# A change to a kernel

A Trainium2 kernel in raw Bass. Each change is traced through the code before it is run; then its result is given, and at the end why.

## The inputs

The reference program's inputs, by name, type and shape:

~~~text
x: float32 [8, 512, 256]
ctx_1024: float32 [8, 512, 256]
mask_SxS2_bk0: bool [512, 512]
L0_xattn_Wq: float32 [256, 256]
L0_xattn_Wk: float32 [256, 256]
L0_xattn_Wv: float32 [256, 256]
L0_xattn_Wo: float32 [256, 256]
L0_xattn_W_bias: float32 [512, 512]
L0_ffn_Ws: float32 [256, 8]
L0_ffn_bs: float32 [8]
L0_ffn_W1: float32 [8, 256, 1024]
L0_ffn_b1: float32 [8, 1024]
L0_ffn_W2: float32 [8, 1024, 256]
L0_ffn_b2: float32 [8, 256]
L1_xattn_Wq: float32 [256, 256]
L1_xattn_Wk: float32 [256, 256]
L1_xattn_Wv: float32 [256, 256]
L1_xattn_Wo: float32 [256, 256]
L1_ffn_Wq: float32 [256, 256]
L1_ffn_bq: float32 [256]
L1_ffn_Wk: float32 [256, 256]
L1_ffn_bk: float32 [256]
L1_ffn_Wv: float32 [256, 256]
L1_ffn_bv: float32 [256]
L1_ffn_Wo: float32 [256, 256]
L1_ffn_bo: float32 [256]
L1_ffn_ln1_g: float32 [256]
L1_ffn_ln1_b: float32 [256]
L1_ffn_ln2_g: float32 [256]
L1_ffn_ln2_b: float32 [256]
L1_ffn_gate_w: float32 [256, 8]
L1_ffn_gate_b: float32 [8]
L1_ffn_W1: float32 [8, 256, 1024]
L1_ffn_b1: float32 [8, 1024]
L1_ffn_W2: float32 [8, 1024, 256]
L1_ffn_b2: float32 [8, 256]
~~~

## The kernel

This version passes the check below. Parts that the changes do not touch are left out, as marked.

~~~python
from contextlib import ExitStack
import concourse.bass as bass
from concourse import mybir
F32 = mybir.dt.float32
BF16 = mybir.dt.bfloat16
U32 = mybir.dt.uint32
U8 = mybir.dt.uint8
ALU = mybir.AluOpType
ACT = mybir.ActivationFunctionType
AX = mybir.AxisListType
P = 128
B, S, D = 8, 512, 256
N = B * S
NC = N // P
CB = S // P
DC = D // P
E, F = 8, 1024
FC = F // P
H, HD = 16, 16
HG = 4
NG = H // HG
HC = H // DC
# ... lines 23 to 25 left out
TILE = TILES_OF["L1"]
# ... lines 27 to 33 left out
STEPS = 3
Q_TERMS = (0, 0, 1, 1, 0, 2)
K_TERMS = (0, 1, 0, 1, 2, 0)
KR = 16 * len(Q_TERMS)
def past(n):
    return n + 1
# ... lines 40 to 42 left out
    def sb(self, name, shape, dt=F32):
        return self.ctx.enter_context(self.nc.sbuf_tensor(f"{self.tag}_{name}", shape, dt))
    def ps(self, name, shape, dt=F32):
        return self.ctx.enter_context(self.nc.psum_tensor(f"{self.tag}_{name}", shape, dt))
    def sem(self, name):
        self.sems.append(self.ctx.enter_context(self.nc.semaphore(f"{self.tag}_{name}")))
        return self.sems[-1]
# ... lines 50 to 57 left out
def alone(eng):
    eng.nop(nofuse=True)
class Chain:
    def __init__(self, eng, sem, base=0):
        self.eng, self.sem, self.base, self.n = eng, sem, base, 0
    def __call__(self, ins):
        ins.then_inc(self.sem, 1)
        self.n += 1
        self.eng.wait_ge(self.sem, past(self.base + self.n))
        if not isinstance(self.base, int):
            alone(self.eng)
    def mark(self, ins):
        ins.then_inc(self.sem, 1)
        self.n += 1
    def await_last(self):
        self.eng.wait_ge(self.sem, past(self.base + self.n))
        alone(self.eng)
def aft_keys(nc, G, a):
    with ExitStack() as ctx:
        st = Stage(nc, ctx, "aft")
        G["aft_sems"] = st.sems
        ctxT = st.sb("ctxT", [P, DC, N])
        wk, wv = st.sb("wk", [P, DC, D]), st.sb("wv", [P, DC, D])
        keys = st.sb("keys", [P, DC, B, S])
# ... lines 82 to 94 left out
        def project(pe, w, b, slot):
            for o in range(DC):
                for m in range(DC):
                    mm = pe.matmul(bank[slot][o][:], w[:, m, o * P:(o + 1) * P], ctxT[:, m, bass.ds(b * S, S)],
                                   start=m == 0, stop=m == DC - 1)
            return mm
# ... lines 101 to 120 left out
            def _(pe):
                for half in range(2):
                    pe.wait_ge(ctx_in[half], past(16 if half else 32))
                    with pe.Fori(half * HALF // 2, (half + 1) * HALF // 2) as pair:
                        for slot in range(2):
                            pe.wait_ge(keys_saved, past((pair * 2 + max(slot - 1, 0)) * DC))
                            alone(pe)
                            project(pe, wk, pair * 2 + slot, slot).then_inc(keys_ps, 1)
                pe.wait_ge(wv_in, past(16))
                pe.wait_ge(keys_saved, past(B * DC))
                with pe.Fori(0, B // 2) as pair:
                    for slot in range(2):
                        pe.wait_ge(summed, past((pair * 2 + max(slot - 1, 0)) * DC))
                        alone(pe)
                        project(pe, wv, pair * 2 + slot, slot).then_inc(vals_ps, 1)
            @block.scalar
            def _(act):
                with act.Fori(0, B // 2) as pair:
                    for slot in range(2):
                        b = pair * 2 + slot
                        act.wait_ge(keys_ps, past(b + 1))
                        for o in range(DC):
                            act.copy(keys[:, o, b, :], bank[slot][o][:]).then_inc(keys_saved, 1)
                with act.Fori(0, B) as b:
                    act.wait_ge(diff_ready, past(b + 1))
                    act.wait_ge(summed, past(b * DC))
                    for o in range(DC):
                        act.activation(ex[:, o, :], diff[:, o, :], ACT.Exp,
                                       accum_out=den[:, o:o + 1]).then_inc(ex_ready, 1)
# ... lines 150 to 206 left out
        ins = dve.bn_stats(stats[:, t, :], src(t))
    chain(ins)
    for t in range(CB):
        ins = dve.bn_aggr(mv[:, t, :], stats[:, t, :])
# ... lines 211 to 217 left out
        ins = dve.tensor_scalar(dst(t), src(t), mv[:, t, 0:1], rstd[:, t:t + 1], ALU.subtract, ALU.mult)
# ... lines 219 to 234 left out
def aft_tokens(nc, G, a):
    with ExitStack() as ctx:
        st = Stage(nc, ctx, "tok")
        G["tok_sems"] = st.sems
        wq, wo, ws = st.sb("wq", [P, DC, D]), st.sb("wo", [P, DC, D]), st.sb("ws", [P, DC, E])
# ... lines 240 to 242 left out
        xn, xnT, yT = st.sb("xn", [P, CB, D]), st.sb("xnT", [P, DC, S]), st.sb("yT", [P, DC, S])
# ... lines 244 to 265 left out
        with nc.Block() as block:
# ... lines 267 to 293 left out
            def _(pe):
                def step(i, parts):
# ... lines 296 to 314 left out
                    if "mix" in parts:
# ... lines 316 to 318 left out
                        for t in range(CB):
                            for m in range(DC):
                                mm = pe.matmul(po[t // 2][:, t % 2 * D:(t % 2 + 1) * D], yT[:, m, t * P:(t + 1) * P],
                                               wo[:, m, :], start=m == 0, stop=m == DC - 1)
                        mm.then_inc(s["out_ps"], 1)
                    if "route" in parts:
# ... lines 325 to 327 left out
                        for t in range(CB):
                            pe.matmul(pl[:, t * E:(t + 1) * E], G["ones"][0:1, :], bs[:], start=True, stop=False)
                            for m in range(DC):
                                mm = pe.matmul(pl[:, t * E:(t + 1) * E], fxT[:, m, t * P:(t + 1) * P], ws[:, m, :],
# ... lines 332 to 362 left out
            def _(pool):
                def step(i, parts):
                    if "norm" in parts:
                        b = i + 1
                        pool.wait_ge(s["stats_ready"], past(b + 1))
                        norm_rstd(pool, G, Chain(pool, s["pchain"], b), mv[0], rstd[0]).then_inc(s["rstd_ready"], 1)
                    if "mix" in parts:
                        b = i - 1
                        pool.wait_ge(s["fstats_ready"], past(b + 1))
                        norm_rstd(pool, G, Chain(pool, s["fpchain"], b), mv[1], rstd[1]).then_inc(s["frstd_ready"], 1)
                pool.memset(zero[:], 0.0).then_inc(s["zeroed"], 1)
                run(pool, step)
            @block.vector
            def _(dve):
# ... lines 377 to 379 left out
                def step(i, parts):
# ... lines 381 to 387 left out
                    if "norm" in parts:
# ... lines 389 to 392 left out
                        dve.wait_ge(s["rstd_ready"], past(bn + 1))
# ... lines 394 to 423 left out
def in_front_dve(dve, chain, rank, scan, keep, pin, pall):
# ... lines 425 to 431 stand in the diff
        cand, took = st.sb("cand", [P, STEPS, E], U32), st.sb("took", [P, STEPS, E])
# ... lines 433 to 435 left out
        reach, cnt, need = st.sb("reach", [P, STEPS, E]), st.sb("cnt", [P, E]), st.sb("need", [P, E])
# ... lines 437 to 444 stand in the diff
        with nc.Block() as block:
            @block.sync
# ... lines 447 to 452 stand in the diff
                chain(dve.memset(low[:], 0))
# ... lines 454 to 459 left out
                with dve.Fori(0, ROUNDS) as i:
                    c = Chain(dve, vchain, i * VPER + INIT)
                    shape = [P, STEPS, E]
# ... lines 463 to 482 left out
                dve.wait_ge(totalled, past(ROUNDS + 1))
# ... lines 484 to 489 left out
                dve.wait_ge(counted, past(ROUNDS + 2))
                dve.wait_ge(totalled, past(ROUNDS + 2))
                in_front_dve(dve, chain, rank, scan, keep, pin, pall)
                chain(dve.scalar_tensor_tensor(out=rv, in0=rv, scalar=1.0, in1=more[:], op0=ALU.add, op1=ALU.mult))
                chain(dve.tensor_scalar(G["place"][:], rank[:], -1.0, None, ALU.add))
# ... lines 495 to 510 stand in the diff
        n_all, I32 = sets * per, mybir.dt.int32
        whole, high, low = (st.sb(n, [P, n_all], I32) for n in ("whole", "high", "low"))
        highf, lowf = st.sb("highf", [P, n_all]), st.sb("lowf", [P, n_all])
        dt = BF16 if cut else F32
        token_parts, weight_parts = (2, 3) if cut else (1, 1)
        parts = token_parts + weight_parts
# ... lines 517 to 527 left out
        vchain, built, summed = (st.sem(n) for n in ("vchain", "built", "summed"))
        INIT, VPER = 7 + (8 if cut else 0), 2 * slabs
        lane = G["lane"]
        with nc.Block() as block:
            @block.sync
            def _(sp):
                st.set_semaphores(sp)
                if cut:
                    st.retire(sp, G["tok_sems"])
# ... lines 537 to 592 left out
            def _(pe):
                with pe.Fori(0, sets) as r:
                    for s in range(slabs):
                        pe.wait_ge(built, past((r * slabs + s + 1) * parts))
                        alone(pe)
                        for i in range(SLAB):
                            mm = pe.matmul(pt[:, bass.ds(r * parts * cols, parts * cols)], hot_low[s % 2][:, i, :],
                                           scaled[s % 2][:, i, :, :].rearrange("p k c -> p (k c)"),
                                           start=s == 0 and i == 0, stop=s == slabs - 1 and i == SLAB - 1)
                        mm.then_inc(summed, 1)
def experts(nc, G, a, tag, gelu):
    rows, sums, tiles, size = G["rows" + tag[1]], G["sum" + tag[1]], TILES[tag], TILES_OF[tag]
    TC = size // P
    with ExitStack() as ctx:
        st = Stage(nc, ctx, "ex" + tag)
# ... lines 608 to 631 left out
        with nc.Block() as block:
# ... lines 633 to 697 left out
            def _(pe):
# ... lines 699 to 705 left out
                def tile(t, slot, pair):
                    pe.wait_ge(w1_in[slot], past((pair + 1) * 32))
                    pe.wait_ge(xgT_ready, past(t + 1))
                    for f in range(FC):
                        pe.wait_ge(hid_ready, past(t * FC + max(f - 1, 0)))
                        for m in range(DC):
                            mm = pe.matmul(ph[f % 2][:], w1[slot][:, m, f * P:(f + 1) * P], xgT[:, m, :],
# ... lines 713 to 717 left out
                    for c in range(TC):
                        pe.wait_ge(ys_ready, past(t * TC + max(c - 1, 0)))
                        for f in range(FC):
                            mm = pe.matmul(po[c % 2][:], hid[:, f, c * P:(c + 1) * P], w2[slot][:, f, :],
# ... lines 722 to 725 left out
            def _(act):
                def tile(t, slot, pair):
                    act.wait_ge(out_ps, past(t * TC))
                    for f in range(FC):
                        act.wait_ge(hid_ps, past(t * FC + f + 1))
                        act.activation(hid[:, f, :], ph[f % 2][:], gelu, bias=b1[slot][:, f:f + 1]).then_inc(hid_ready, 1)
                run(act, tile)
# ... lines 733 to 763 left out
ROUND = CB * HG
QUADS = ROUND // HG
# ... lines 766 to 771 stand in the diff
    return PIECES.get(name[0], 1) if name[:3] != "neg" else 1
def job_table(self_, first, last):
# ... lines 774 to 793 stand in the diff
        return (b - 1) * len(self.names[False, False][bank]) + (
            len(self.BEFORE[bank]) + len(self.names[True, False][bank]))
    def index(self, bank, b, first, last, name):
        return self.base(bank, b) + self.names[first, last][bank].index(name)
    def behind(self, bank):
        return self.base(bank, B - 1) + len(self.names[False, True][bank])
# ... lines 800 to 813 stand in the diff
        prob = [st.sb(f"prob{i}", [P, S]) for i in range(PROBS)]
        outT, rec = st.sb("outT", [P, S]), st.sb("rec", [P, CB, HG])
        att, attT = st.sb("att", [P, CB, D]), st.sb("attT", [P, DC, S])
        pm = [st.ps(f"pm{i}", [P, S]) for i in range(TOPS)]
        ps = [st.ps(f"ps{i}", [P, S]) for i in range(2)]
# ... lines 819 to 823 left out
        if self_:
# ... lines 825 to 834 left out
            uT = st.sb("uT", [P, DC, S])
# ... lines 836 to 850 stand in the diff
            return max(k for k in range(PER) if k % TOPS == i) + 1 - PER
# ... lines 852 to 869 left out
        with nc.Block() as block:
            @block.sync
            def _(sp):
                st.set_semaphores(sp)
                def load_x(here, name):
                    sp.dma_start(X[:, here, :], G["sum0"][0][0:N, :].rearrange("(c p) d -> p c d", p=P)[:, here, :]
# ... lines 876 to 882 stand in the diff
                        sp.dma_start(dst[:], a[f"{tag}_{name}"]).then_inc(s["loaded"], 16)
                    with nc.allow_non_contiguous_dma(reason="256 single values, once"):
                        sp.dma_start(bv[:], a[f"{tag}_bv"].rearrange("o (m p) -> p (o m)", p=P)
                                     ).then_inc(s["loaded"], 16)
# ... lines 887 to 899 stand in the diff
                def negatives(b, par, g, index):
                    sp.wait_ge(s["free_d"], past(index + 1))
                    sp.dma_start(stack["q"][par][KR:KR + 3, g * HG:(g + 1) * HG, :], negT[:]).then_inc(s["neg_in"], 16)
                def store_rows(b):
                    sp.wait_ge(s["u_ready"], past(b + 1))
# ... lines 905 to 912 stand in the diff
                    negatives(0, 0, 0, 0)
# ... lines 914 to 925 stand in the diff
                    if self_ and not first:
                        store_rows(b - 1)
                    if not last:
                        fill(b + 1, 1 - par, 1)
                        negatives(b + 1, 1 - par, 0, job_index("d", b, "neg0+"))
# ... lines 931 to 936 left out
            def _(pe):
# ... lines 938 to 941 left out
                def project(w, x_, o, pieces):
                    for m in pieces:
                        mm = pe.matmul(pj["a"][:], w[:, m, o * P:(o + 1) * P], x_[:, m, :],
                                       start=m == 0, stop=m == DC - 1)
                    return mm
                def by_token(bank, xT_, w, half, pieces):
                    for i in pieces:
                        t, out = half * 2 + i, pj[bank][:, i * D:(i + 1) * D]
                        for m in range(DC):
                            mm = pe.matmul(out, xT_[:, m, t * P:(t + 1) * P], w[:, m, :],
                                           start=m == 0, stop=m == DC - 1)
                    return mm
                def job(b, bank, name, index, piece=None):
                    pieces = range(2) if piece is None else (piece,)
                    kind, i = name[:-1] if name[-1] in "+-" else name, 0
                    kind, i = (kind, 0) if kind == "logits" else (kind[:-1], int(kind[-1]))
                    if 0 in pieces and not (isinstance(index, int) and index == 0):
                        pe.wait_ge(s["free_" + bank], past(index))
                    if kind == "turn":
# ... lines 961 to 971 stand in the diff
                            ins = pe.transpose(pj["d"][:].bitcast(BF16)[0:3 * HG, t * P:(t + 1) * P],
                                               neg3[:, t, :, :].rearrange("p k h -> p (k h)"), G["identb"][:])
                    elif kind == "out":
                        pe.wait_ge(s["o_saved"], past(b * NG + i + 1))
# ... lines 976 to 992 left out
                def max_step(b, par, g, n):
                    i = g * ROUND + n
                    h, t = g * HG + n % HG, n // HG
# ... lines 996 to 1009 stand in the diff
                        pe.wait_ge(s["p_ready"], past(b * PER + i - 1))
                    mm = pe.matmul(ps[i % 2][:], stack["k"][par][0:KR + 3, h, kc * P:(kc + 1) * P],
                                   stack["q"][par][0:KR + 3, h, :], start=True, stop=self_)
                    if not self_:
                        mm = pe.matmul(ps[i % 2][:], G["identb"][:], G["bias"][1][:, kc, :], start=False, stop=True)
                    mm.then_inc(s["s_ps"], 1)
# ... lines 1016 to 1021 stand in the diff
                    elif kc == 0:
                        pe.wait_ge(s["o_saved"], past(b * NG + g))
                    for j in range(HG):
                        h = g * HG + j
                        mm = pe.matmul(po[j * 32:j * 32 + 32, :], vals[par][:, kc, h * VW:h * VW + 32],
                                       prob[(i + j) % PROBS][:], start=kc == 0, stop=kc == CB - 1)
                    mm.then_inc(s["pv_done"], 1)
                def before():
                    pe.wait_ge(s["loaded"], past(16 * LOADS))
                    if self_:
                        pe.wait_ge(s["spread"], past(1))
                        for m in range(DC):
# ... lines 1034 to 1040 stand in the diff
                    job(0, "d", "neg0+", 0)
                    for n in range(ROUND):
                        max_step(0, 0, 1, n)
                def batch(b, par):
                    first, last = first_last(b)
                    pe.wait_ge(s["free_a"], past(J.base("a", b)))
                    for g in range(NG):
                        for n in range(ROUND):
                            for bank, name, piece in jobs_at(b, g * ROUND + n):
# ... lines 1050 to 1052 left out
                                if piece == 0 and name == "logits-":
                                    pe.wait_ge(s["free_a"], past(job_index("a", b, "u1-") + 1))
# ... lines 1055 to 1067 left out
                def behind():
# ... lines 1069 to 1074 left out
                    pe.wait_ge(s["free_a"], past(na + 2))
                    job(B - 1, "d", "y0-", nd + 1)
                    job(B - 1, "d", "y1-", nd + 2)
                    if self_:
                        job(B - 1, "a", "u0-", na + 2)
                        job(B - 1, "a", "u1-", na + 3)
                        pe.wait_ge(s["free_a"], past(na + 4))
# ... lines 1082 to 1084 left out
            def _(act):
                def job(b, par, name, index):
                    kind, i = name[:-2], int(name[-2])
                    act.wait_ge(s["job_a"], past(index + 1))
                    if kind == "turn":
# ... lines 1090 to 1096 stand in the diff
                        else:
                            ins = act.copy(full[kind][:, i, :], pj["a"][:])
                    elif kind == "v":
                        if isinstance(b, int) and b < 2 and i == 0:
                            act.wait_ge(s["cleared"], past(3 * b + 3))
# ... lines 1102 to 1107 left out
                    ins.then_inc(s["free_a"], 1)
                def save_group(b, g):
                    act.wait_ge(s["pv_done"], past(b * NG * QUADS + (g + 1) * QUADS))
                    act.copy(outT[:], po[:]).then_inc(s["o_saved"], 1)
                def router_exp(b):
                    act.wait_ge(s["shift_ready"], past(b + 1))
                    act.activation(wide[1][:], wide[0][:], ACT.Exp).then_inc(s["rexp_ready"], 1)
# ... lines 1115 to 1121 stand in the diff
                    for g in range(NG):
                        for n in range(ROUND):
                            i = g * ROUND + n
                            if n == LAG - HG and (g or not first):
                                pb, pg = (b, g - 1) if g else (b - 1, NG - 1)
# ... lines 1127 to 1131 left out
                            act.wait_ge(s["s_ps"], past(b * PER + i + 1))
                            if n % HG == 0 and not (isinstance(b, int) and b == 0 and i < PROBS):
                                act.wait_ge(s["pv_done"], past(b * NG * QUADS + i // HG - 1))
                            act.activation(prob[i % PROBS][:], ps[i % 2][:], ACT.Exp, scale=SCALE).then_inc(s["p_ready"], 1)
# ... lines 1136 to 1145 left out
            @block.gpsimd
# ... lines 1147 to 1159 stand in the diff
                        chain(pool.tensor_copy(mid, x_))
                        pool.tensor_tensor(lo, x_, mid, ALU.subtract).then_inc(s[f"cut{o}"], 1)
                def index_a(b, name):
                    first = isinstance(b, int) and b == 1
                    return J.index("a", b - 1, first, False, name)
                def norm(b):
                    pool.wait_ge(s["stats_ready"], past(b + 1))
                    norm_rstd(pool, G, chain, mv, rstd).then_inc(s["rstd_ready"], 1)
                def keep(b, par):
# ... lines 1169 to 1171 left out
                    alone(pool)
# ... lines 1173 to 1180 stand in the diff
                    pool.memset(heads(vals[i])[:, :, :, HD:HD + 1], 1.0).then_inc(s["cleared"], 1)
                    pool.wait_ge(s["cleared"], past(3 * i + 3))
# ... lines 1183 to 1185 left out
                def add_y(b, par):
# ... lines 1187 to 1189 left out
                    if not (isinstance(b, int) and b == 0):
                        pool.wait_ge(s["rows_stored"], past(b * 16))
                        alone(pool)
                    pool.tensor_tensor(u2[:], yn[:], ukept[par][:], ALU.add).then_inc(s["u_ready"], 1)
                    pool.wait_ge(s["u_ready"], past(b + 1))
                    alone(pool)
# ... lines 1196 to 1210 stand in the diff
                        chain.base, chain.n = (b - 1) * PPER + start[0], 0
                    elif last:
                        chain.base, chain.n = start[0] + (B - 2) * PPER, 0
                    if not last:
# ... lines 1215 to 1234 left out
            def _(dve):
                chain = Chain(dve, s["vchain"])
                def norm_chunk(b, t):
                    if not self_ and isinstance(b, int) and t == 0:
                        dve.wait_ge(s["x_rest" if b else "x_first"], past(16))
# ... lines 1240 to 1246 left out
                def apply_chunk(b, t):
                    if t == 0:
                        dve.wait_ge(s["rstd_ready"], past(b + 1))
                        dve.wait_ge(s["stats_ready"], past(b + 1))
                        if not (isinstance(b, int) and b == 0):
                            dve.wait_ge(s["job_a"], past(J.base("a", b - 1)))
# ... lines 1253 to 1286 left out
                def job(b, name, index):
                    kind, i = (name[:-1], 0) if name == "logits-" else (name.rstrip("+-")[:-1], int(name.rstrip("+-")[-1]))
# ... lines 1289 to 1425 left out
        st = Stage(nc, ctx, "top")
        tiles = TILES["L1"]
        ahead, tie = st.sb("ahead", [P, NC, E, E]), st.sb("tie", [P, NC, E, E])
        rank, chosen, at, got = (st.sb(n, [P, E, NC]) for n in ("rank", "chosen", "at", "got"))
        front, scan, keep = (st.sb(n, [P, E * NC]) for n in ("front", "scan", "keep"))
        full = st.sb("full", [P, E, N // TILE])
        steps, size, first, last = (st.sb(n, [P, w]) for n, w in
                                    (("steps", N // TILE), ("size", E), ("first", E), ("last", E)))
# ... lines 1434 to 1443 left out
            def _(sp):
                st.set_semaphores(sp)
            @block.tensor
            def _(pe):
                pe.wait_ge(flagged, past(1))
                in_front_pe(pe, G, pin, pall, chosen[:].rearrange("p e c -> p (e c)")).then_inc(counted, 1)
# ... lines 1450 to 1483 left out
def finish(nc, G, a, out):
    with ExitStack() as ctx:
        st = Stage(nc, ctx, "fin")
# ... lines 1487 to 1491 left out
        gain_in, chunked, stats_ready, pchain, rstd_ready, normed, gained_v, gained_p, ready, stored = (
# ... lines 1493 to 1499 left out
        with nc.Block() as block:
            @block.sync
            def _(sp):
                st.set_semaphores(sp)
                for b in range(B):
                    sp.dma_start(batch(Y, b), batch(G["sum1"][0][0:N, :].rearrange("(c p) d -> p c d", p=P), b)
                                 ).then_inc(y_in[b], 16)
                    if b == 0:
                        sp.dma_start(gain[:], a["L1_ln2_g"].broadcast_to([P, D])).then_inc(gain_in, 16)
                for b in range(B):
                    sp.wait_ge(ready, past(b + 1))
                    sp.dma_start(batch(out.rearrange("b (c p) d -> p (b c) d", p=P), b), batch(X, b)
                                 ).then_inc(stored, 16)
                sp.wait_ge(stored, past(16 * B))
            @block.gpsimd
            def _(pool):
                chain = Chain(pool, pchain)
                def rstds(b):
                    here = slice(b * CB, (b + 1) * CB)
                    pool.wait_ge(stats_ready, past(b + 1))
                    chain(pool.tensor_scalar(rstd[:, here], mv[:, here, 1], EPS, None, ALU.add))
                    chain(pool.tensor_tensor(rstd[:, here], rstd[:, here], G["mhalf"][:, 0:CB], ALU.pow))
                    chain(pool.tensor_tensor(nbias[:, here], mv[:, here, 0], rstd[:, here], ALU.mult))
                    pool.tensor_scalar(nbias[:, here], nbias[:, here], -1.0, None, ALU.mult).then_inc(rstd_ready, 1)
                pool.wait_ge(gain_in, past(16))
                for b in range(B):
                    rstds(b)
                    if b % 2:
                        pool.wait_ge(normed, past(b))
                        gain_mult(pool, b - 1).then_inc(gained_p, 1)
            @block.scalar
            def _(act):
                for b in range(B):
                    act.wait_ge(y_in[b], past(16))
                    act.wait_ge(rstd_ready, past(b + 1))
                    for c in range(b * CB, (b + 1) * CB):
                        ins = act.activation(Y[:, c, :], Y[:, c, :], ACT.Identity, bias=nbias[:, c:c + 1],
                                             scale=rstd[:, c:c + 1])
                    ins.then_inc(normed, 1)
# ... lines 1539 to 1563 left out
                    write(b)
def build(nc, a, out):
# ... lines 1566 to 1573 stand in the diff
            "ones": sb("ones", [P, P]), "mhalf": sb("mhalf", [P, CB]), "lower": sb("lower", [P, E, E]),
            "lane": sb("lane", [P, P]), "token1": sb("token1", [P, NC]), "spare1": sb("spare1", [P, 1]),
            "bias": [sb(f"bias{i}", [P, CB, S], BF16) for i in range(2)],
            "ratio": sb("ratio", [P, DC, B]), "prob": sb("prob", [P, NC, E]),
            "place": sb("place", [P, E * NC]), "weight": sb("weight", [P, E * NC]),
            "row": sb("row", [P, COLS], U32), "roww": sb("roww", [P, COLS]),
# ... lines 1580 to 1589 stand in the diff
        attention(nc, G, a, "L1", True)
# ... lines 1591 to 1632 left out
~~~

## The check

Each version is built for the chip and then run in the instruction-level simulator with its race detector on. The run must end, and the outputs must be finite and agree with the reference within bounds. A version can fail by a data race, a semaphore race, a deadlock, NaN or inf, wrong values, a read of memory that it has not written, or a refusal by the build. The simulator fills memory that was never written with NaN and refuses most reads of bytes that still belong to an earlier tile.

## Change 1, to the kernel above

~~~diff
--- before.py
+++ after.py
@@ -425,7 +425,9 @@
     chain(dve.tensor_tensor_scan(scan[:], keep[:], pall[:, 0:E * NC], 0.0, ALU.mult, ALU.add))
     chain(dve.tensor_tensor(rank[:], scan[:], pall[:, 0:E * NC], ALU.subtract))
     chain(dve.tensor_tensor(rank[:], rank[:], pin[:, 0:E * NC], ALU.add))
-def expert_choice(nc, G):
+def value_heads(t):
+    return t[:, :, 0:H * VW].rearrange("p c (h w) -> p c h w", w=VW)
+def expert_choice(nc, G, a):
     with ExitStack() as ctx:
         st = Stage(nc, ctx, "pick")
         low, gained = st.sb("low", [P, E], U32), st.sb("gained", [P, E], U32)
@@ -437,8 +439,18 @@
         unit = st.sb("unit", [P, 1], U32)
         keep, rank, scan = (st.sb(n, [P, E * NC]) for n in ("keep", "rank", "scan"))
         ptot, pin, pall = st.ps("ptot", [P, S]), st.ps("pin", [P, S]), st.ps("pall", [P, S])
+        wk, wv = st.sb("wk", [P, DC, D]), st.sb("wv", [P, DC, D])
+        src = [st.sb(f"src{i}", [P, DC, S]) for i in range(2)]
+        kf = [st.sb(f"kf{i}", [P, DC, S]) for i in range(2)]
+        kparts = [[st.sb(f"k{i}{k}", [P, DC, S], BF16) for k in range(3)] for i in range(2)]
+        vals = [st.sb(f"vals{i}", [P, CB, VROW]) for i in range(2)]
+        pk, pv = ([st.ps(f"{n}{i}", [P, S]) for i in range(2)] for n in ("pk", "pv"))
         vchain, counted, totalled = (st.sem(n) for n in ("vchain", "counted", "totalled"))
+        w_in, k_ps, k_saved, v_ps, v_saved, kchain, k_cut, framed = (st.sem(n) for n in (
+            "w_in", "k_ps", "k_saved", "v_ps", "v_saved", "kchain", "k_cut", "framed"))
+        src_in, k_out, v_out = ([st.sem(f"{n}{i}") for i in range(2)] for n in ("src_in", "k_out", "v_out"))
         prob = G["prob"][:].rearrange("p c e -> p e c")
+        KOUT = len(K_TERMS) * 16
         def wide(t):
             return t.unsqueeze(2).broadcast_to([P, E, NC])
         VPER, INIT, ROUNDS = 7, 4 + STEPS, BITS // 2
@@ -447,6 +459,60 @@
             def _(sp):
                 st.set_semaphores(sp)
                 st.retire(sp, G["aft_sems"])
+                def load_source(b):
+                    sp.dma_start(src[b % 2][:], a["ctxT"].rearrange("(c p) n -> p c n", p=P)[:, :, b * S:(b + 1) * S]
+                                 ).then_inc(src_in[b % 2], 16)
+                sp.dma_start(wk[:], a["L1x_Wk"].rearrange("(c p) n -> p c n", p=P)).then_inc(w_in, 16)
+                load_source(0)
+                sp.dma_start(wv[:], a["L1x_Wv"].rearrange("(c p) n -> p c n", p=P)).then_inc(w_in, 16)
+                load_source(1)
+                for b in range(B):
+                    sp.wait_ge(k_cut, past((b + 1) * DC))
+                    for k, part in enumerate(K_TERMS):
+                        sp.dma_start(
+                            G["kstack"][b, :, k].rearrange("o d h s -> (d h) o s"), kparts[b % 2][part][:]
+                        ).then_inc(k_out[b % 2], 16)
+                    sp.wait_ge(v_saved, past((b + 1) * 2))
+                    sp.dma_start(G["values"][b], vals[b % 2][:]).then_inc(v_out[b % 2], 16)
+                    if b + 2 < B:
+                        sp.wait_ge(v_ps, past((b + 1) * 2))
+                        load_source(b + 2)
+                for i in range(2):
+                    sp.wait_ge(k_out[i], past(B // 2 * KOUT))
+                    sp.wait_ge(v_out[i], past(B // 2 * 16))
+            @block.scalar
+            def _(act):
+                for b in range(B):
+                    for o in range(DC):
+                        act.wait_ge(k_ps, past(b * DC + o + 1))
+                        if b >= 2:
+                            act.wait_ge(k_cut, past((b - 1) * DC))
+                        act.copy(kf[b % 2][:, o, :], pk[o][:]).then_inc(k_saved, 1)
+                    for i in range(2):
+                        act.wait_ge(v_ps, past(b * 2 + i + 1))
+                        if b < 2:
+                            act.wait_ge(framed, past(2 * (b + 1)))
+                        else:
+                            act.wait_ge(v_out[b % 2], past(b // 2 * 16))
+                        act.copy(value_heads(vals[b % 2])[:, 2 * i:2 * i + 2, :, 0:HD],
+                                 pv[i][:].rearrange("p (t h d) -> p t h d", t=2, h=H)).then_inc(v_saved, 1)
+            @block.gpsimd
+            def _(pool):
+                chain = Chain(pool, kchain)
+                for i in range(2):
+                    pool.memset(vals[i][:], 0.0).then_inc(framed, 1)
+                    pool.wait_ge(framed, past(2 * i + 1))
+                    pool.memset(value_heads(vals[i])[:, :, :, HD:HD + 1], 1.0).then_inc(framed, 1)
+                for b in range(B):
+                    for o in range(DC):
+                        x_, (hi, mid, lo) = kf[b % 2][:, o, :], (p[:, o, :] for p in kparts[b % 2])
+                        pool.wait_ge(k_saved, past(b * DC + o + 1))
+                        if b >= 2:
+                            pool.wait_ge(k_out[b % 2], past(b // 2 * KOUT))
+                        chain(pool.tensor_copy(hi, x_))
+                        chain(pool.tensor_tensor(x_, x_, hi, ALU.subtract))
+                        chain(pool.tensor_copy(mid, x_))
+                        pool.tensor_tensor(lo, x_, mid, ALU.subtract).then_inc(k_cut, 1)
             @block.vector
             def _(dve):
                 chain = Chain(dve, vchain)
@@ -495,16 +561,39 @@
                 chain(dve.tensor_copy(G["weight"][:].rearrange("p (e c) -> p e c", c=NC), prob))
             @block.tensor
             def _(pe):
-                with pe.Fori(0, ROUNDS) as i:
+                def keys(b):
+                    pe.wait_ge(src_in[b % 2], past((b // 2 + 1) * 16))
+                    if b == 0:
+                        pe.wait_ge(w_in, past(32))
+                    for o in range(DC):
+                        if b:
+                            pe.wait_ge(k_saved, past((b - 1) * DC + o + 1))
+                        for m in range(DC):
+                            mm = pe.matmul(pk[o][:], wk[:, m, o * P:(o + 1) * P], src[b % 2][:, m, :],
+                                           start=m == 0, stop=m == DC - 1)
+                        mm.then_inc(k_ps, 1)
+                def values(b):
+                    for i in range(2):
+                        if b:
+                            pe.wait_ge(v_saved, past((b - 1) * 2 + i + 1))
+                        for t in range(2):
+                            for m in range(DC):
+                                mm = pe.matmul(pv[i][:, t * D:(t + 1) * D],
+                                               src[b % 2][:, m, (2 * i + t) * P:(2 * i + t + 1) * P], wv[:, m, :],
+                                               start=m == 0, stop=m == DC - 1)
+                        mm.then_inc(v_ps, 1)
+                for i in range(ROUNDS):
                     pe.wait_ge(counted, past(i + 1))
                     pe.matmul(ptot[:, 0:STEPS * E], G["ones"][:], reach[:].rearrange("p k e -> p (k e)"),
                               start=True, stop=True).then_inc(totalled, 1)
+                    (values if i % 2 else keys)(i // 2)
                 pe.wait_ge(counted, past(ROUNDS + 1))
                 eq = equal[:].rearrange("p e c -> p (e c)")
                 in_front_pe(pe, G, pin, pall, eq)
                 pe.matmul(ptot[:, 0:E], G["ones"][:], cnt[:], start=True, stop=True).then_inc(totalled, 1)
                 pe.wait_ge(counted, past(ROUNDS + 2))
                 in_front_pe(pe, G, pin, pall, more[:].rearrange("p e c -> p (e c)")).then_inc(totalled, 1)
+                values(B - 1)
 def lists(nc, G, tag, sets, per, cols, cut):
     with ExitStack() as ctx:
         st = Stage(nc, ctx, "li" + tag)
@@ -766,6 +855,7 @@
 PROBS = 2 * HG
 LAG = HG + 2
 VW = HD + 1
+VROW = H * VW + 32 - VW
 TOPS = 3
 PIECES = {"k": 2, "q": 2, "v": 2, "y": 2, "l": 2}
 def job_pieces(name):
@@ -774,20 +864,25 @@
     jobs = [(7, "d", "neg1"), (23, "d", "neg2"), (39, "d", "neg3"),
             (20, "d", "out0"), (36, "d", "out1"), (52, "d", "out2")]
     if not last:
-        jobs += [(11, "a", "turn0+"), (13, "a", "turn1+"), (15, "a", "k0+"), (18, "a", "q0+"),
-                 (21, "a", "k1+"), (24, "a", "q1+"), (27, "a", "v0+"), (30, "a", "v1+"), (55, "d", "neg0+")]
+        jobs += [(11, "a", "turn0+"), (13, "a", "turn1+"), (55, "d", "neg0+")]
+    if not last and self_:
+        jobs += [(15, "a", "k0+"), (18, "a", "q0+"), (21, "a", "k1+"), (24, "a", "q1+"), (27, "a", "v0+"), (30, "a", "v1+")]
+    elif not last:
+        jobs += [(15, "a", "q0+"), (18, "a", "q1+")]
     if not first:
         jobs += [(4, "d", "out3-"), (7, "a", "att0-"), (9, "a", "att1-"), (11, "d", "y0-"), (14, "d", "y1-")]
         if self_:
             jobs += [(47, "a", "u0-"), (50, "a", "u1-"), (57, "d", "logits-")]
     return sorted(jobs)
 class Jobs:
-    BEFORE = {"a": ["turn0+", "turn1+", "k0+", "q0+", "k1+", "q1+", "v0+", "v1+"], "d": ["neg0+"]}
+    OWN = ["turn0+", "turn1+", "k0+", "q0+", "k1+", "q1+", "v0+", "v1+"]
+    CROSS = ["turn0+", "turn1+", "q0+", "q1+"]
     BEHIND = {"d": ["out3-", "y0-", "y1-"], "a": ["att0-", "att1-"]}
     def __init__(self, self_):
         names = {k: {bank: [n for _, b, n in job_table(self_, *k) if b == bank] for bank in "ad"}
                  for k in ((True, False), (False, False), (False, True))}
         self.names, self.self_ = names, self_
+        self.BEFORE = {"a": self.OWN if self_ else self.CROSS, "d": ["neg0+"]}
     def base(self, bank, b):
         if isinstance(b, int) and b == 0:
             return len(self.BEFORE[bank])
@@ -800,14 +895,15 @@
 def attention(nc, G, a, tag, self_):
     with ExitStack() as ctx:
         st = Stage(nc, ctx, "at" + tag)
-        wq, wk, wv, wo = (st.sb(n, [P, DC, D]) for n in ("wq", "wk", "wv", "wo"))
+        wq, wo = (st.sb(n, [P, DC, D]) for n in ("wq", "wo"))
+        wk, wv = (st.sb(n, [P, DC, D]) for n in ("wk", "wv")) if self_ else (None, None)
+        cuts = "kq" if self_ else "q"
         stats, mv, rstd = st.sb("stats", [P, CB, 6]), st.sb("mv", [P, CB, 2]), st.sb("rstd", [P, CB])
         xn, xnT = st.sb("xn", [P, CB, D]), st.sb("xnT", [P, DC, S])
-        src = xnT if self_ else st.sb("src", [P, DC, S])
-        full = {n: st.sb(f"{n}f", [P, DC, S]) for n in "qk"}
-        parts = {n: [st.sb(f"{n}{k}", [P, DC, S], BF16) for k in range(3)] for n in "qk"}
+        full = {n: st.sb(f"{n}f", [P, DC, S]) for n in cuts}
+        parts = {n: [st.sb(f"{n}{k}", [P, DC, S], BF16) for k in range(3)] for n in cuts}
         stack = {n: [st.sb(f"{n}stack{i}", [KR + 3, H, S], BF16) for i in range(2)] for n in "qk"}
-        vals = [st.sb(f"vals{i}", [P, CB, H * VW + 32 - VW]) for i in range(2)]
+        vals = [st.sb(f"vals{i}", [P, CB, VROW]) for i in range(2)]
         tops, rest = [st.sb(f"tops{i}", [P, CB, HG]) for i in range(2)], st.sb("rest", [P, CB, HG])
         neg3 = st.sb("neg3", [P, CB, 3, HG], BF16)
         negT = st.sb("negT", [3 * HG, S], BF16)
@@ -836,15 +932,15 @@
             ymv, yrstd = st.sb("ymv", [P, CB, 2]), st.sb("yrstd", [P, CB])
             bias = {"q": bq, "k": bk}
         else:
-            names += ["src_in", "x_first", "x_rest"]
+            names += ["vals_in", "keys_in0", "keys_in1", "x_first", "x_rest"]
             junk = st.sb("junk", [P, TOPS, S], BF16)
         s = {n: st.sem(n) for n in names}
         X, J = G["x"], Jobs(self_)
         PER = NG * ROUND
-        LOADS = 4 + (8 if self_ else 0)
-        QK = ("k", "q") * 2
-        def heads(t):
-            return t[:, :, 0:H * VW].rearrange("p c (h w) -> p c h w", w=VW)
+        LOADS = 2 + (10 if self_ else 0)
+        STACKED = len(cuts) * len(Q_TERMS) * 16
+        CLEARS = 3 if self_ else 1
+        heads = value_heads
         def tops_before(i):
             if i >= TOPS:
                 return i - TOPS + 1
@@ -876,7 +972,7 @@
                                  ).then_inc(s[name], 16)
                 if not self_:
                     load_x(slice(0, CB), "x_first")
-                for dst, name in ((wk, "Wk"), (wq, "Wq"), (wv, "Wv"), (wo, "Wo")):
+                for dst, name in ((wk, "Wk"), (wq, "Wq"), (wv, "Wv"), (wo, "Wo")) if self_ else ((wq, "Wq"), (wo, "Wo")):
                     sp.dma_start(dst[:], a[f"{tag}_{name}"].rearrange("(c p) n -> p c n", p=P)).then_inc(s["loaded"], 16)
                 if self_:
                     for dst, name in ((bq, "bq"), (bk, "bk")):
@@ -887,13 +983,18 @@
                     for dst, name, width in ((bo, "bo", D), (gb, "gate_b", E), (gain, "ln1_g", D), (shift, "ln1_b", D)):
                         sp.dma_start(dst[:], a[f"{tag}_{name}"].broadcast_to([P, width])).then_inc(s["loaded"], 16)
                     sp.dma_start(gw[:], a[f"{tag}_gate_w"].rearrange("(c p) n -> p c n", p=P)).then_inc(s["loaded"], 16)
-                def load_source(b):
-                    if not self_:
-                        sp.dma_start(src[:], a["ctxT"].rearrange("(c p) n -> p c n", p=P)[:, :, bass.ds(b * S, S)]
-                                     ).then_inc(s["src_in"], 16)
+                def load_keys(b, par):
+                    for o in range(DC):
+                        sp.dma_start(stack["k"][par][0:KR, o * HC:(o + 1) * HC, :],
+                                     G["kstack"][bass.ds(b, 1), o].rearrange("b k d h s -> (b k d) h s")
+                                     ).then_inc(s[f"keys_in{o}"], 16)
+                def load_values(b, par):
+                    sp.dma_start(vals[par][:], G["values"][bass.ds(b, 1)].rearrange("b p c w -> p (b c) w")
+                                 ).then_inc(s["vals_in"], 16)
                 def fill(b, par, o):
-                    for i, (n, terms) in enumerate((("k", K_TERMS), ("q", Q_TERMS))):
-                        sp.wait_ge(s[f"cut{o}"], past(b * 2 + i + 1))
+                    for i, n in enumerate(cuts):
+                        terms = {"k": K_TERMS, "q": Q_TERMS}[n]
+                        sp.wait_ge(s[f"cut{o}"], past(b * len(cuts) + i + 1))
                         for k, part in enumerate(terms):
                             sp.dma_start(stack[n][par][16 * k:16 * k + 16, o * HC:(o + 1) * HC, :],
                                          parts[n][part][:, o, :]).then_inc(s[f"stacked{o}"], 16)
@@ -905,8 +1006,9 @@
                     sp.dma_start(G["rows1"].rearrange("(c p) d -> p c d", p=P)[:, bass.ds(b * CB, CB), :], u2[:]
                                  ).then_inc(s["rows_stored"], 16)
                 def before():
-                    load_source(0)
                     if not self_:
+                        load_keys(0, 0)
+                        load_values(0, 0)
                         load_x(slice(CB, NC), "x_rest")
                     fill(0, 0, 0)
                     fill(0, 0, 1)
@@ -914,12 +1016,17 @@
                 def batch(b, par):
                     first, last = first_last(b)
                     if not last and not self_:
-                        sp.wait_ge(s["job_a"], past(J.base("a", b)))
+                        sp.wait_ge(s["s_ps"], past(b * PER))
                         alone(sp)
-                        load_source(b + 1)
+                        load_keys(b + 1, 1 - par)
                     negatives(b, par, 1, job_index("d", b, "neg1"))
+                    if not last and not self_:
+                        sp.wait_ge(s["pv_done"], past(b * NG * QUADS))
+                        alone(sp)
+                        load_values(b + 1, 1 - par)
                     if not last:
-                        sp.wait_ge(s["s_ps"], past(b * PER))
+                        if self_:
+                            sp.wait_ge(s["s_ps"], past(b * PER))
                         fill(b + 1, 1 - par, 0)
                     negatives(b, par, 2, job_index("d", b, "neg2"))
                     negatives(b, par, 3, job_index("d", b, "neg3"))
@@ -961,11 +1068,9 @@
                         pe.wait_ge(s["xn_ready"], past(b + 1))
                         ins = turn_chunk("a", xn, i)
                     elif kind in ("k", "q"):
-                        if kind == "k" and 0 in pieces and not self_:
-                            pe.wait_ge(s["src_in"], past((b + 1) * 16))
-                        ins = project({"k": wk, "q": wq}[kind], {"k": src, "q": xnT}[kind], i, pieces)
+                        ins = project({"k": wk, "q": wq}[kind], xnT, i, pieces)
                     elif kind == "v":
-                        ins = by_token("a", src, wv, i, pieces)
+                        ins = by_token("a", xnT, wv, i, pieces)
                     elif kind == "neg":
                         pe.wait_ge(s["neg_ready"], past(b * NG + i + 1))
                         for t in range(CB):
@@ -996,14 +1101,16 @@
                     if not (isinstance(b, int) and b == 0 and i < TOPS):
                         pe.wait_ge(s["m_done"], past(b * PER + tops_before(i)))
                     if n == 0 and g % 2 == 0:
-                        pe.wait_ge(s[f"stacked{g // 2}"], past((b + 1) * 2 * len(Q_TERMS) * 16))
+                        pe.wait_ge(s[f"stacked{g // 2}"], past((b + 1) * STACKED))
+                        if not self_:
+                            pe.wait_ge(s[f"keys_in{g // 2}"], past((b + 1) * 16))
                     pe.matmul(pm[i % TOPS][:], stack["q"][par][0:KR, h, t * P:(t + 1) * P],
                               stack["k"][par][0:KR, h, :], start=True, stop=True).then_inc(s["m_ps"], 1)
                 def score_step(b, par, g, n):
                     i = g * ROUND + n
                     kc, h = n // HG, g * HG + n % HG
                     if isinstance(b, int) and b == 0 and g < 2 and n == 0:
-                        pe.wait_ge(s["cleared"], past(3 * g + 3))
+                        pe.wait_ge(s["cleared"], past(CLEARS * (g + 1)))
                     if n == 0:
                         pe.wait_ge(s["neg_in"], past((b * NG + g + 1) * 16))
                     if not (isinstance(b, int) and b == 0 and i < 2):
@@ -1016,6 +1123,8 @@
                 def value_quad(b, par, g, kc):
                     i = g * ROUND + kc * HG
                     pe.wait_ge(s["p_ready"], past(b * PER + i + HG))
+                    if kc == 0 and g == 0 and not self_:
+                        pe.wait_ge(s["vals_in"], past((b + 1) * 16))
                     if kc == 0 and isinstance(b, int) and b == 0 and g == 0:
                         if self_:
                             pe.wait_ge(s["folded"], past(1))
@@ -1034,7 +1143,7 @@
                             mm = pe.matmul(po[:, 0:D], prob[0][:, m * P:(m + 1) * P], wo[:, m, :],
                                            start=m == 0, stop=m == DC - 1)
                         mm.then_inc(s["fold_ps"], 1)
-                    for n, name in enumerate(Jobs.BEFORE["a"]):
+                    for n, name in enumerate(J.BEFORE["a"]):
                         job(0, "a", name, n)
                     for n in range(ROUND):
                         max_step(0, 0, 0, n)
@@ -1090,7 +1199,7 @@
                         ins = act.copy(xnT[:, i, :], pj["a"][:])
                     elif kind in ("k", "q"):
                         if not (isinstance(b, int) and b == 0):
-                            act.wait_ge(s[f"cut{i}"], past((b - 1) * 2 + (1 if kind == "k" else 2)))
+                            act.wait_ge(s[f"cut{i}"], past((b - 1) * len(cuts) + cuts.index(kind) + 1))
                         if self_:
                             ins = act.activation(full[kind][:, i, :], pj["a"][:], ACT.Identity,
                                                  bias=bias[kind][:, i:i + 1])
@@ -1115,7 +1224,7 @@
                 def before():
                     if self_:
                         act.wait_ge(s["loaded"], past(16 * LOADS))
-                    for n, name in enumerate(Jobs.BEFORE["a"]):
+                    for n, name in enumerate(J.BEFORE["a"]):
                         job(0, 0, name, n)
                 def batch(b, par):
                     first, last = first_last(b)
@@ -1147,13 +1256,13 @@
             def _(pool):
                 chain = Chain(pool, s["pchain"])
                 def cut(b, o):
-                    for i, n in enumerate("kq"):
+                    for n in cuts:
                         x_, (hi, mid, lo) = full[n][:, o, :], (p[:, o, :] for p in parts[n])
                         if isinstance(b, int) and b == 0:
-                            pool.wait_ge(s["free_a"], past(Jobs.BEFORE["a"].index(f"{n}{o}+") + 1))
+                            pool.wait_ge(s["free_a"], past(J.BEFORE["a"].index(f"{n}{o}+") + 1))
                         else:
                             pool.wait_ge(s["free_a"], past(index_a(b, f"{n}{o}+") + 1))
-                            pool.wait_ge(s[f"stacked{o}"], past(b * 2 * len(Q_TERMS) * 16))
+                            pool.wait_ge(s[f"stacked{o}"], past(b * STACKED))
                         alone(pool)
                         chain(pool.tensor_copy(hi, x_))
                         chain(pool.tensor_tensor(x_, x_, hi, ALU.subtract))
@@ -1173,8 +1282,14 @@
                     pool.tensor_tensor(ukept[par][:], xn[:], shift[:].unsqueeze(1).broadcast_to([P, CB, D]),
                                        ALU.add).then_inc(s["xn_kept"], 1)
                 def clear(i):
-                    pool.wait_ge(s["cut1" if i else "rstd_ready"], past(i + 1))
+                    if self_:
+                        pool.wait_ge(s["cut1" if i else "rstd_ready"], past(i + 1))
+                    elif i:
+                        pool.wait_ge(s["cut1"], past(1))
                     pool.memset(stack["k"][i][KR:KR + 3, :, :], 1.0).then_inc(s["cleared"], 1)
+                    if not self_:
+                        pool.wait_ge(s["cleared"], past(i + 1))
+                        return
                     pool.wait_ge(s["cleared"], past(3 * i + 1))
                     pool.memset(vals[i][:], 0.0).then_inc(s["cleared"], 1)
                     pool.wait_ge(s["cleared"], past(3 * i + 2))
@@ -1196,15 +1311,18 @@
                     rr = X[:, bass.ds(b * CB, CB), :]
                     chain(pool.tensor_tensor(rr, rr, u2[:], ALU.add))
                 def before():
+                    if not self_:
+                        clear(0)
                     norm(0)
-                    clear(0)
+                    if self_:
+                        clear(0)
                     cut(0, 0)
                     cut(0, 1)
                     clear(1)
                     if self_:
                         pool.wait_ge(s["loaded"], past(16 * LOADS))
                         keep(0, 0)
-                PPER = 12 + 1 + (3 if self_ else 0)
+                PPER = 6 * len(cuts) + 1 + (3 if self_ else 0)
                 def batch(b, par):
                     first, last = first_last(b)
                     if not isinstance(b, int):
@@ -1566,8 +1684,8 @@
     with ExitStack() as ctx:
         def sb(name, shape, dt=F32):
             return ctx.enter_context(nc.sbuf_tensor(name, shape, dt))
-        def dram(name, shape):
-            return nc.dram_tensor(name, shape, F32, kind="Internal").ap()
+        def dram(name, shape, dt=F32):
+            return nc.dram_tensor(name, shape, dt, kind="Internal").ap()
         G = {
             "x": sb("x", [P, NC, D]),
             "ident": sb("ident", [P, P]), "identb": sb("identb", [P, P], BF16), "before": sb("before", [P, P]),
@@ -1580,10 +1698,11 @@
             "owner": sb("owner", [1, TILES["L1"]], mybir.dt.int32),
             "rows0": dram("rows0", [N + P, D]), "rows1": dram("rows1", [N + P, D]),
             "sum0": [dram("sum0", [N + P, D])], "sum1": [dram("sum1", [N + P, D])],
+            "kstack": dram("kstack", [B, DC, len(K_TERMS), 16, HC, S], BF16), "values": dram("values", [B, P, CB, VROW]),
         }
         aft_keys(nc, G, a)
         aft_tokens(nc, G, a)
-        expert_choice(nc, G)
+        expert_choice(nc, G, a)
         lists(nc, G, "L0", E, NC, CAP // P, True)
         experts(nc, G, a, "L0", ACT.Gelu_apprx_tanh)
         attention(nc, G, a, "L1x", False)
~~~

### Trace

1. Hunks in order.
- `value_heads` is added and `expert_choice` takes `a`. The pick stage gains wk, wv, src[2], kf[2], kparts, vals[2], PSUM pk[2] and pv[2], and 14 semaphores.
- Sync, scalar and gpsimd programs there save the projected keys and values, cut the keys and store both to DRAM `kstack` and `values`.
- The tensor program unrolls the rounds and interleaves `keys` and `values`.
- `VROW` is named. The job table and `BEFORE` lose k and v for cross attention.
- Attention for L1x drops wk, wv and src. It loads stack["k"] and vals from DRAM on `keys_in0`, `keys_in1` and `vals_in`.
- `STACKED`, `CLEARS` and `PPER` are rescaled; `clear` is split; the `build` dict gains two DRAM tensors.

2. Are the pick stage's PSUM and shapes legal? Banks are ptot, pin, pall, pk0, pk1, pv0, pv1: 7 of 8, each 512 fp32. `pv[i]` holds two 256-column groups opened one after the other. The second start clears bits only, and the first group is already complete, so no sum is lost. GpSimd touches kf, kparts and vals only, all SBUF.

3. Does each batch get projected exactly once? `(values if i % 2 else keys)(i // 2)` followed by `values(B - 1)` fits ROUNDS = 15: i=0 keys(0), i=1 values(0), i=14 keys(7), then values(7). BITS is in a left-out line; 15 rounds matches the trailing call.

4. Reuse of src: load_source(2) follows `v_ps` past(2), so values(0) and keys(0) have finished, and PE's wait on src_in[0] past(16) came earlier. The two loads in flight at the start, 0 and 1, have separate semaphores. At b=6 no load is issued. Closed by the parity split.

5. Reuse of kf and kparts: the ACT copy at b=2 waits k_cut past(2), which is batch 0. Pool at b=2 waits k_out[0] past(96), six DMAs of 16. At b=7 the wait is past(3·96), batches 1, 3 and 5. The final SP wait is 4·96. A next group of k_out DMAs needs k_cut, which follows Pool's wait on the earlier group, so those increments do not mix.

6. Reuse of vals in pick: b=0 waits framed past(2), b=1 past(4), b=2 v_out[0] past(16). The DMA follows v_saved, hence ACT, hence both memsets. All 287 columns have been written: zeros, ones, then heads. pk[o] is rewritten only after k_saved (b-1)*2+o+1, and pv[i] likewise with v_saved.

7. DRAM layout: the store sends partition p as (d h), d*8+h, into [o,k,d,h,s]. The load reads (k d) as 96 partitions, h as 8 and s as 512, into rows 0:96 and heads o*8 onward. This equals the layout that `fill` produced from a 128-row part into [16, 8, 512]. The merges with a size-1 b depend on the rearrange helper, which is not printed.

8. Job counts for cross: BEFORE["a"] is 4 long and the first batch's "+" list for bank a is also turn0, turn1, q0, q1. cut0 rises once per batch, so past(b+1) in `fill` and (b-1)+1 in ACT agree. STACKED = 96 per o. PPER = 6+1 = 7, with three chained pool operations per o. CLEARS = 1, with two memsets in all.

9. Overwrite of stack["k"][1-par] and vals[1-par]: `s_ps` past(b*PER) says that every score of batch b-1 is done. TensorE matmuls complete in program order by the Trainium skill's TensorE page, so the max steps are done too. `pv_done` past(b*16) covers the value quads of batch b-1. The bytes are safe.

10. Can increments from two loads meet one wait? `vals_in` first. load_values(1) is issued after negatives(0,..,1), which waits for job neg1 at step 7. ACT's save at n == LAG - HG = 2 waits for the previous group's fourth quad, which fits quad kc at step 4·kc+5. Quad 0, with its vals_in wait, then comes at step 5, before neg1. PE's wait therefore precedes the new load, as far as the hidden step loop allows.

11. The same question for `keys_in0`. In `before`, SP runs negatives(0,0,0,0), which waits free_d for neg0+. On PE that job follows max_step(0,0,0,n), whose n=0 waits keys_in0 past(16). Only then does batch 0 issue load_keys(1,1). Ordered.

12. `keys_in1` next. Its wait stands under `if n == 0 and g % 2 == 0` with index g // 2, so at max_step(b, par, 2, 0). PE's `before` runs only groups 0 and 1, so the wait on past(16) = 17 comes in batch 0. SP's gate for load_keys(1,1) is `s_ps` past(0), trivially met, and before it stand the waits of fill(0,0,0), fill(0,0,1) and neg0. Nothing between makes SP, or anything that SP waits on, observe the o=1 half of load_keys(0,0) by a wait on keys_in1 itself.
If nothing else orders them, both o=1 loads can thus be in flight, each adding 16 to keys_in1. The wait at 17 could then be met by a mix of their engines' increments.

13. Does queue order close it? Both loads come from SP, but the Trainium skill's DMA page says completion is not FIFO per issuing engine, and that two DMAs in flight on one semaphore can let a wait pass before the first has landed. fill(0,0,0) and fill(0,0,1) follow on SP but wait only cut0 and cut1. No wait on keys_in1 itself closes it.

14. Middle trip b=3: the gate is s_ps past(3·64), the last score of batch 2. If max steps run 32 ahead, as `before` starts them, the wait keys_in1 past(64) stands at step 0 of batch 3, after that score. load_keys(4) may be issued first, so the question repeats. Batch 7 issues no load. The old code's `stacked1` had no such gap: fill(b+1,..,1) came after negatives(b,..,3), whose job follows group 2's maxes.

15. Remaining places: `clear(0)` writes rows 96:99 only, disjoint from the loaded rows 0:96. Fill for cross lost its own s_ps wait, but the same wait stands earlier in the SP batch. No cycle appears: load_values waits for quads that PE issues around step 2 of batch b.

16. Weighing: data flow, counts and reuse hold. The one open point is keys_in1, where load_keys(b+1) is not ordered behind the wait for load_keys(b). That order behind the wait is missing in the first batch by program order, whatever the timing. A related stale read of stack["k"] would come through the same wait. The forecast is a semaphore race on keys_in1; the remaining doubt is whether the checker counts two DMAs of one queue as unordered.

Verdict before the run: it fails with a semaphore race (chance of passing: 22 in 100).

### Result

The version passed the check. It also gave the right result on a Trainium2 chip.

## Why change 1 passed

A near version failed with a data race:

~~~text
RaceCondition: Serialization hazard (Pool instruction with Q7 core 0 writing SBUF partitions 96-111 then Pool instruction with Q7 core 6 writing SBUF partitions 96-111): the earlier instruction is Pool instruction #210 and engine Pool is only synchronized with Pool instructions through #209 when the current instruction issues; two Q7 cores both reading, or both writing, the same 16 SBUF partitions at the same time can corrupt data and hang the Pool engine (seen on trn2 hardware). Make the Pool engine wait for the earlier instruction's completion before it issues the current one.
Earlier instruction:
[cut]
~~~

From that version to this one:

~~~diff
--- before.py
+++ after.py
@@ -933,5 +933,5 @@
             bias = {"q": bq, "k": bk}
         else:
-            names += ["vals_in", "x_first", "x_rest"]
+            names += ["vals_in", "keys_in0", "keys_in1", "x_first", "x_rest"]
             junk = st.sb("junk", [P, TOPS, S], BF16)
         s = {n: st.sem(n) for n in names}
@@ -939,5 +939,5 @@
         PER = NG * ROUND
         LOADS = 2 + (10 if self_ else 0)
-        STACKED = (2 * len(Q_TERMS) if self_ else 1 + len(Q_TERMS)) * 16
+        STACKED = len(cuts) * len(Q_TERMS) * 16
         CLEARS = 3 if self_ else 1
         heads = value_heads
@@ -988,5 +988,5 @@
                         sp.dma_start(stack["k"][par][0:KR, o * HC:(o + 1) * HC, :],
                                      G["kstack"][bass.ds(b, 1), o].rearrange("b k d h s -> (b k d) h s")
-                                     ).then_inc(s[f"stacked{o}"], 16)
+                                     ).then_inc(s[f"keys_in{o}"], 16)
                 def load_values(b, par):
                     sp.dma_start(vals[par][:], G["values"][bass.ds(b, 1)].rearrange("b p c w -> p (b c) w")
@@ -1103,4 +1103,6 @@
                     if n == 0 and g % 2 == 0:
                         pe.wait_ge(s[f"stacked{g // 2}"], past((b + 1) * STACKED))
+                        if not self_:
+                            pe.wait_ge(s[f"keys_in{g // 2}"], past((b + 1) * 16))
                     pe.matmul(pm[i % TOPS][:], stack["q"][par][0:KR, h, t * P:(t + 1) * P],
                               stack["k"][par][0:KR, h, :], start=True, stop=True).then_inc(s["m_ps"], 1)
@@ -1283,6 +1285,9 @@
                     if self_:
                         pool.wait_ge(s["cut1" if i else "rstd_ready"], past(i + 1))
+                    elif i:
+                        pool.wait_ge(s["cut1"], past(1))
                     pool.memset(stack["k"][i][KR:KR + 3, :, :], 1.0).then_inc(s["cleared"], 1)
                     if not self_:
+                        pool.wait_ge(s["cleared"], past(i + 1))
                         return
                     pool.wait_ge(s["cleared"], past(3 * i + 1))
~~~

The tightest place is GpSimd's `clear` for cross attention. `pool.memset(stack["k"][i][KR:KR + 3, :, :], 1.0)` starts at partition KR = 96. Q7 cores count from the operand's start partition, so core 0 writes there. In a 128-partition instruction starting at 0, core 6 owns 96-111. Pool order does not order the cores.

The message gives the deciding rule: Pool must wait for the earlier instruction before another core writes those 16 partitions. The Trainium skill's GPSIMD page agrees that consecutive Pool instructions are no barrier.

The near version returned straight after the memset. Its message has core 0 then core 6, synchronized only through #209 where #210 is needed. The pair is likely `clear(0)` and the first write of `norm(0)`; #210 is not named. Here `pool.wait_ge(s["cleared"], past(i + 1))` closes that direction: past(1) for i = 0, past(2) for i = 1.

The reverse direction, core 6 in `cut(0, 1)` then core 0 in `clear(1)`, is closed by `pool.wait_ge(s["cut1"], past(1))`. No run shows that wait removed alone (not run).

In the kernel before the change, the `cut1`/`rstd_ready` wait stood before this memset and `cleared` past(3 * i + 1) after it.

The trace in hindsight. Step 12 led to the wrong forecast: "Nothing between makes SP, or anything that SP waits on, observe the o=1 half". The printed lines put no wait on `keys_in1` between the two loads, but SP's wait for neg0+ follows PE's wait on `stacked0`, whose DMAs SP queued behind the first load; the DMA page's warning is about two DMAs in flight. Step 16 nevertheless made it the verdict while admitting doubt over how the checker treats two DMAs from one queue. The passing version still has no wait on `keys_in1` between the two loads; the checker reported nothing and the chip's result was right. Why the checker accepted it is not printed.

The real risk was missed. Step 15 said `clear(0)` "writes rows 96:99 only, disjoint from the loaded rows 0:96", comparing it with the DMA alone and not with its Pool neighbours. Step 8 counted the two memsets without their start partition. KR = 16 * 6 = 96, the 128-partition tiles that `cut` and `norm` work on, and the two added waits were all printed and would have shown what needed closing.

To carry over. When a change moves a GpSimd instruction that starts off partition 0, or drops its followers, map the Q7 cores from each operand's start partition and check for a completion wait between it and each Pool neighbour that touches the same 16 partitions.
